# Pass A context-scale bound: the vector and pool steps are reordered within a slot, and the early/late shares of the context splits are rebalanced

A Trainium2 kernel in raw Bass, reviewed for correctness before it was run.

## The reference

~~~python
import numpy as np
import jax
import jax.numpy as jnp
def _softmax(x, axis=-1):
    return jax.nn.softmax(x, axis=axis)
def _gelu(x):
    return jax.nn.gelu(x, approximate=True)
def _silu(x):
    return jax.nn.silu(x)
def _sigmoid(x):
    return jax.nn.sigmoid(x)
def _layernorm(x, axis=-1, eps=1e-05):
    m = jnp.mean(x, axis=axis, keepdims=True)
    v = jnp.var(x, axis=axis, keepdims=True)
    return (x - m) / jnp.sqrt(v + eps)
def _scatter_add(tgt, idx, src, axis=0):
    return tgt.at[idx].add(src)
def _segment_sum(src, seg, n):
    return jax.ops.segment_sum(src, seg, n)
kernel_name = 'mk_xattn_ffn_d2_seqx_r2_6b9350'
def setup_inputs(seed: int=0):
    np.random.seed(seed)
    _w = jnp.asarray
    def _rec_inputs():
        import jax
        import jax.numpy as jnp
        _rk = jax.random.key(seed)
        x = -0.0003929 + 0.9999 * jax.random.normal(jax.random.fold_in(_rk, 1), (8, 512, 2048), jnp.float32)
        _lenS = 512 - jax.random.randint(jax.random.fold_in(_rk, 7), (8,), 0, max(1, 512 // 4) + 1, jnp.int32)
        _lenS2 = 512 - jax.random.randint(jax.random.fold_in(_rk, 8), (8,), 0, max(1, 512 // 4) + 1, jnp.int32)
        _ctx_4096P = jax.random.normal(jax.random.fold_in(_rk, 11), (8, 16, 2048), jnp.float32)
        _ctx_4096c = jax.random.dirichlet(jax.random.fold_in(_rk, 511), 0.3 * jnp.ones((16,), jnp.float32), (8, 512))
        _ctx_4096t = jnp.einsum('bsk,bkd->bsd', _ctx_4096c, _ctx_4096P)
        _ctx_4096t = _ctx_4096t * jax.lax.rsqrt(jnp.mean(jnp.square(_ctx_4096t)) + 1e-12) * 0.953939
        ctx_4096 = 2.81802e-05 + 1.00001 * (_ctx_4096t + 0.3 * jax.random.normal(jax.random.fold_in(_rk, 611), (8, 512, 2048), jnp.float32))
        return (x, ctx_4096)
    x, ctx_4096 = _rec_inputs()
    def _L0_xattn_setup():
        import jax, jax.numpy as jnp
        import numpy as np
        EMB_DIM = 256
        HEADS = 8
        key = jax.random.key(seed)
        kq, kk, kv = jax.random.split(key, 3)
        B, C, N = (8, EMB_DIM, 2048)
        q = jax.random.normal(kq, (B, C, N), dtype=jnp.float32)
        k = jax.random.normal(kk, (B, C, N), dtype=jnp.float32)
        v = jax.random.normal(kv, (B, C, N), dtype=jnp.float32)
        return {'q': q, 'k': k, 'v': v}
    _L0_xattn_all = _L0_xattn_setup()
    _L0_xattn_in = {k: v for k, v in _L0_xattn_all.items() if k in ()}
    del _L0_xattn_all
    def _L0_ffn_setup():
        import jax, jax.numpy as jnp
        import numpy as np
        R = 16
        LORA_ALPHA = 16
        SCALING = LORA_ALPHA / R
        key = jax.random.key(seed)
        kx, kr, ka = jax.random.split(key, 3)
        B, S, D, DO, E = (4, 1024, 2048, 2048, 8)
        x = jax.random.normal(kx, (B, S, D), dtype=jnp.float32)
        bound_r = 1.0 / np.sqrt(D)
        route_w = jax.random.uniform(kr, (E, D), jnp.float32, -bound_r, bound_r)
        bound_a = 1.0 / np.sqrt(D)
        A = jax.random.uniform(ka, (E, R, D), jnp.float32, -bound_a, bound_a)
        kb = jax.random.fold_in(key, 7)
        Bw = jax.random.normal(kb, (E, DO, R), dtype=jnp.float32) * 0.02
        return {'x': x, 'route_w': route_w, 'A': A, 'Bw': Bw}
    _L0_ffn_all = _L0_ffn_setup()
    _L0_ffn_in = {k: v for k, v in _L0_ffn_all.items() if k in ('route_w', 'A', 'Bw')}
    del _L0_ffn_all
    def _L1_xattn_setup():
        import jax, jax.numpy as jnp
        import numpy as np
        key = jax.random.key(seed)
        k1, k2 = jax.random.split(key)
        B, Lq, Lk, D = (16, 512, 1024, 2048)
        query = jax.random.normal(k1, (B, Lq, D), dtype=jnp.float32)
        key_t = jax.random.normal(k2, (B, Lk, D), dtype=jnp.float32)
        return {'query': query, 'key': key_t}
    _L1_xattn_all = _L1_xattn_setup()
    _L1_xattn_in = {k: v for k, v in _L1_xattn_all.items() if k in ()}
    del _L1_xattn_all
    def _L1_ffn_setup():
        import jax, jax.numpy as jnp
        import numpy as np
        RANKS = (8, 16, 32, 64)
        TOPK = 1
        SCALING = 1.0 / 4
        key = jax.random.key(seed)
        ks = jax.random.split(key, 7)
        D_IN, D_OUT, MAX_R, N_RANKS = (2048, 2048, 64, len(RANKS))
        B_, S_ = (4, 1024)
        return {'hidden_states': jax.random.normal(ks[0], (B_, S_, D_IN), jnp.float32), 'W': jax.random.normal(ks[1], (D_OUT, D_IN), jnp.float32) * 0.02, 'b': jax.random.normal(ks[2], (D_OUT,), jnp.float32) * 0.02, 'A': jax.random.normal(ks[3], (MAX_R, D_IN), jnp.float32) * 0.02, 'B': jnp.zeros((D_OUT, MAX_R), jnp.float32) + jax.random.normal(ks[4], (D_OUT, MAX_R), jnp.float32) * 0.02, 'gate_w': jax.random.normal(ks[5], (N_RANKS, D_IN), jnp.float32) * 0.02, 'gate_b': jax.random.normal(ks[6], (N_RANKS,), jnp.float32) * 0.02}
    _L1_ffn_all = _L1_ffn_setup()
    _L1_ffn_in = {k: v for k, v in _L1_ffn_all.items() if k in ('W', 'b', 'A', 'B', 'gate_w', 'gate_b')}
    del _L1_ffn_all
    return {'x': x, 'ctx_4096': ctx_4096, 'L0_ffn_route_w': _L0_ffn_in['route_w'], 'L0_ffn_A': _L0_ffn_in['A'], 'L0_ffn_Bw': _L0_ffn_in['Bw'], 'L1_ffn_W': _L1_ffn_in['W'], 'L1_ffn_b': _L1_ffn_in['b'], 'L1_ffn_A': _L1_ffn_in['A'], 'L1_ffn_B': _L1_ffn_in['B'], 'L1_ffn_gate_w': _L1_ffn_in['gate_w'], 'L1_ffn_gate_b': _L1_ffn_in['gate_b']}
def reference(x, ctx_4096, L0_ffn_route_w, L0_ffn_A, L0_ffn_Bw, L1_ffn_W, L1_ffn_b, L1_ffn_A, L1_ffn_B, L1_ffn_gate_w, L1_ffn_gate_b):
    import jax
    import jax.numpy as jnp
    def _L0_xattn_ref(q, k, v):
        import jax, jax.numpy as jnp
        import numpy as np
        EMB_DIM = 256
        HEADS = 8
        B, C, N = q.shape
        H = HEADS
        dh = C // H
        qh = q.transpose(0, 2, 1).reshape(B, N, H, dh)
        kh = k.transpose(0, 2, 1).reshape(B, N, H, dh)
        vh = v.transpose(0, 2, 1).reshape(B, N, H, dh)
        qh = jax.nn.softmax(qh, axis=3)
        kh = jax.nn.softmax(kh, axis=1)
        kvs = jnp.einsum('bnhd,bnhe->bhde', kh, vh)
        out = jnp.einsum('bnhd,bhde->bnhe', qh, kvs)
        return out.transpose(0, 2, 3, 1).reshape(B, C, N)
    def _L0_ffn_ref(x, route_w, A, Bw):
        import jax, jax.numpy as jnp
        import numpy as np
        R = 16
        LORA_ALPHA = 16
        SCALING = LORA_ALPHA / R
        logits = jnp.einsum('bsd,ed->bse', x, route_w)
        topk_v, topk_idx = jax.lax.top_k(logits, 1)
        E = logits.shape[-1]
        route_weight = jax.nn.one_hot(topk_idx[..., 0], E, dtype=logits.dtype) * topk_v
        h = jnp.einsum('bsd,erd->bser', x, A)
        wh = route_weight[..., None] * h
        out = jnp.einsum('bser,eor->bso', wh, Bw) * SCALING
        return out
    def _L1_xattn_ref(query, key):
        import jax, jax.numpy as jnp
        import numpy as np
        a = jnp.einsum('bqd,bkd->bqk', query, key)
        e = jax.nn.softmax(a, axis=-1)
        c = jnp.einsum('bqk,bkd->bqd', e, key)
        return c
    def _L1_ffn_ref(hidden_states, W, b, A, B, gate_w, gate_b):
        import jax, jax.numpy as jnp
        import numpy as np
        RANKS = (8, 16, 32, 64)
        TOPK = 1
        SCALING = 1.0 / 4
        bsz, seq, d_in = hidden_states.shape
        out = jnp.einsum('bsd,od->bso', hidden_states, W) + b
        x = hidden_states.reshape(-1, d_in)
        scores = x @ gate_w.T + gate_b
        probs = jax.nn.softmax(scores, axis=-1)
        routing_weights, selected = jax.lax.top_k(probs, TOPK)
        routing_weights = routing_weights / jnp.sum(routing_weights, axis=-1, keepdims=True)
        lora_outputs = jnp.stack([x @ A[:r, :].T @ B[:, :r].T for r in RANKS], axis=1)
        sel = jnp.take_along_axis(lora_outputs, selected[:, :, None], axis=1)
        final = jnp.sum(sel * routing_weights[:, :, None], axis=1)
        return out + final.reshape(bsz, seq, -1)
    x = x + _L0_xattn_ref(_layernorm(x, axis=-1), ctx_4096, ctx_4096)
    x = x + _L0_ffn_ref(_layernorm(x, axis=-1), L0_ffn_route_w, L0_ffn_A, L0_ffn_Bw)
    x = x + _L1_xattn_ref(_layernorm(x, axis=-1), ctx_4096)
    x = x + _L1_ffn_ref(_layernorm(x, axis=-1), L1_ffn_W, L1_ffn_b, L1_ffn_A, L1_ffn_B, L1_ffn_gate_w, L1_ffn_gate_b)
    return x
_drawn_inputs = setup_inputs
def setup_inputs(seed=0):
    import zlib
    import numpy as np
    out = dict(_drawn_inputs(seed))
    spreads = {}
    factors = {'L1_ffn_b': 5.379, 'L1_ffn_gate_b': 35.16}
    for name, (base, spread) in spreads.items():
        noise = np.random.default_rng([zlib.crc32(name.encode()), seed]).standard_normal(out[name].shape)
        drawn = base * np.exp(spread * noise) if base else spread * noise
        out[name] = jnp.asarray(drawn.astype(out[name].dtype))
    for name, factor in factors.items():
        out[name] = (out[name] * factor).astype(out[name].dtype)
    return out
~~~

## The kernel before

This version passed the check below.

Parts that the change does not touch are left out, as marked.

~~~python
from contextlib import ExitStack
import concourse.bass as bass
from concourse import mybir
F32 = mybir.dt.float32
F16 = mybir.dt.float16
BF16 = mybir.dt.bfloat16
U32 = mybir.dt.uint32
ALU = mybir.AluOpType
ACT = mybir.ActivationFunctionType
AX_X = mybir.AxisListType.X
P = 128
D = 2048
DC = D // P
ROWS = 512
TPB = ROWS // P
HD = 64
Q = 512
NQ = D // Q
E = 8
R = 16
ER = E * R
EPS = 1e-5
RING = 4
NUM = 2 * HD + 2
NUM_FILLS = [3, 3, 3, 3, 3, 1]
MAXR = 64
NG = 4
RANKS = (8, 16, 32, 64)
AG = MAXR + NG
CTOP = 2.0 ** 14
PS = 4096.0
BIAS_ROW = 2.0 ** 14
XS = 64.0
TOP = 4096.0
# ... lines 35 to 39 left out
class Counted:
    def __init__(self, sem, stages, tiles, slots_per_round, first):
        self.sem, self.stages, self.tiles, self.first = sem, stages, tiles, first
        self.per_round = slots_per_round * sum(k for _, k, _ in stages)
    def _count(self, slot, stage, k):
        total = 0
        for s in range(self.first, slot.n + 1):
            for name, raises, offset in self.stages:
                if s == slot.n and name == stage:
                    total += k
                    return total + slot.rounds * self.per_round
# ... lines 51 to 59 left out
class Banks:
    def __init__(self, nc, ctx, name, filled):
        self.filled = filled
        self.banks = [ctx.enter_context(nc.psum_tensor(f"{name}_bank{k}", [P, Q], F32)) for k in range(RING)]
        self.emptied = [ctx.enter_context(nc.semaphore(f"{name}_emptied{k}")) for k in range(RING)]
# ... lines 65 to 100 left out
def split_product(nc, dst, left, right, blocks, stop=True, before=None, done=0):
    for c in range(done, blocks):
        if before:
            before(c)
        for n, (hl, hr) in enumerate(((0, 0), (0, 1), (1, 0))):
            last = nc.tensor.matmul(dst, left(hl, c), right(hr, c), start=(c == 0 and n == 0),
                                    stop=(stop and c == blocks - 1 and n == 2))
    return last
def wait(eng, sem, value):
    if isinstance(value, int) and value <= 0:
        return
    eng.wait_ge(sem, value)
class Shared:
    def __init__(self, nc, ctx, tiles):
        def sb(name, shape, dt=F32):
            return ctx.enter_context(nc.sbuf_tensor(name, shape, dt))
# ... lines 117 to 126 left out
        self.x_loaded = [ctx.enter_context(nc.semaphore(f"bx_loaded{j}")) for j in range(4)]
        self.ag_loaded = ctx.enter_context(nc.semaphore("bag_loaded"))
def pass_a(nc, ctx, x, c_rows, c_cols, ra, bwt, w, ag, b_up, bias, shared, x3):
# ... lines 130 to 133 left out
    per_round = 2 * TPB
    first = -2
    def sb(name, shape, dt=F32):
        return ctx.enter_context(nc.sbuf_tensor(name, shape, dt))
    def sem(name):
        return ctx.enter_context(nc.semaphore(name))
# ... lines 140 to 194 left out
    def counted(name, stages):
        return Counted(sem(name), stages, tiles, per_round, first)
    T_STAGES = [("expT", 4, 1), ("scores", 1, -2), ("whT", 1, -1), ("probT", 1, -2), ("ln2T", 4, 0), ("ln3T", 4, -1)]
    W_STAGES = [("down", 1, -1), ("num", 6, 0), ("attn1", 4, 0), ("kvs", 1, 1), ("up", 4, -1), ("pv", 4, -2)]
    tbank = Banks(nc, ctx, "t", counted("t_filled", T_STAGES))
    wbank = Banks(nc, ctx, "w", counted("w_filled", W_STAGES))
    steps = counted("steps", [("down", 4, -1), ("num", 6, 0), ("scores", 1, -2), ("attn1", 4, 0),
                              ("kvs", 2, 1), ("up", 4, -1), ("ln1", 4, 1), ("pv", 2, -2)])
    stats_ready = counted("stats_ready", [("attn1", 1, 0), ("up", 1, -1), ("ln1", 1, 1)])
    pool_steps = counted("pool_steps", [("attn1", 2, 0), ("up", 3, -1), ("ln1", 2, 1)])
    high_ready = counted("t_high", [("expT", 4, 1), ("probT", 1, -2), ("ln3T", 4, -1)])
    scan_loaded = counted("scan_loaded", [("scan", 16, 0)])
    scanned = counted("scanned", [("scan", 1, 0)])
    rstd_ready = counted("rstd_ready", [("attn1", 1, 0), ("up", 1, -1), ("ln1", 1, 1)])
    wh_ready = counted("wh_ready", [("down", 1, -1)])
    smax_ready = counted("smax_ready", [("scores", 1, -2)])
    cmax_ready = counted("cmax_ready", [("cexp", 1, 2)])
    cexp_ready = counted("cexp_ready", [("cexp", 1, 2)])
    q_ready = counted("q_ready", [("q", 1, 1)])
    ln2_ready = counted("ln2_ready", [("ln2", 1, 0)])
    ln3_ready = counted("ln3_ready", [("ln3", 1, -1)])
    c_loaded = counted("c_loaded", [("load", 16, 2)])
    x_loaded = [sem(f"x_loaded{j}") for j in range(TPB)]
    x_stored = [sem(f"x_stored{j}") for j in range(TPB)]
    t_loaded = [sem(f"t_loaded{j}") for j in range(NQ)]
    n_loaded = [sem(f"n_loaded{j}") for j in range(NQ)]
    const_loaded = sem("const_loaded")
    const_ready = sem("const_ready")
    ident_blank = sem("ident_blank")
    csums_ready = sem("csums_ready")
    t_high = sem("ctxT_high")
    t_low = sem("ctxT_low")
    n_high = sem("ctxN_high")
    n_low = sem("ctxN_low")
    cbound_ready = sem("cbound_ready")
    gbound_ready = sem("gbound_ready")
    cscale_steps = sem("cscale_steps")
    cscale_ready = sem("cscale_ready")
    ag_loaded = sem("ag_loaded")
    ag_scanned = sem("ag_scanned")
    tmax_blank = sem("tmax_blank")
    up_loaded = sem("up_loaded")
    tmax_ready = sem("tmax_ready")
    gmax_ready = sem("gmax_ready")
    scale_steps = sem("scale_steps")
    w0_loaded = [sem(f"w0_loaded{k}") for k in range(NQ)]
    w_high = sem("w0_high")
    w_low = sem("w0_low")
    kv_blank = sem("kv_blank")
    LN1, LN2, LN3 = 0, 1, 2
    B_EARLY, T_EARLY, N_EARLY = 8, 6, 10
    W_EARLY = 8
    def batch(slot, offset):
        return (slot.n + offset) // TPB + 2 * slot.rounds, (slot.n + offset) % TPB
    def here(slot, offset):
        return 0 <= slot.n + offset < tiles
    with nc.Block() as block:
        @block.sync
        def _(sp):
            def load_cols(b, parity):
                for k in range(NQ):
                    sp.dma_start(ctxT[parity].raw(4 * k, 4), c_cols[bass.ds(b * P, P), k * 4:k * 4 + 4, :]
                                 ).then_inc(t_loaded[k], 16)
            def load_x(b, j):
                sp.dma_start(xt[:, j, :], x[bass.ds(b * ROWS + j * P, P), :]).then_inc(x_loaded[j], 16)
            def stages(slot):
                if here(slot, 2):
                    b, j = batch(slot, 2)
                    if here(slot, 1):
                        tbank.wait_read(sp, "expT", slot, 3)
                    sp.dma_start(crow[:], c_rows[bass.ds(b * ROWS + j * P, P), :]).then_inc(c_loaded.sem, 16)
                if slot.n == first:
                    load_x(0, 0)
                    load_cols(0, 0)
                    sp.dma_start(ra_sb[:], ra).then_inc(const_loaded, 16)
                    sp.dma_start(bwt_sb[:], bwt).then_inc(const_loaded, 16)
                    sp.dma_start(ln2T[:].rearrange("p c a -> p (c a)")[:, 0:DC * AG], ag.rearrange("p c a -> p (c a)")
                                 ).then_inc(ag_loaded, 16)
                    sp.dma_start(work_a[0:MAXR].rearrange("p a b -> p (a b)"), b_up).then_inc(up_loaded, 16)
                    sp.dma_start(work_a[MAXR:MAXR + 1].rearrange("p a b -> p (a b)"), bias).then_inc(up_loaded, 16)
                    for k in range(NQ):
                        sp.dma_start(ctxN.raw(4 * k, 4),
                                     c_rows[0:ROWS, k * Q:(k + 1) * Q].rearrange("(a p) n -> p a n", p=P)
                                     ).then_inc(n_loaded[k], 16)
                if slot.n == 0:
                    load_cols(1, 1)
                b, j = batch(slot, 0)
                if here(slot, 0):
# ... lines 283 to 286 left out
                    sp.dma_start(ln2T[:].rearrange("p c a -> p (c a)")[:, 0:share],
                                 w[bass.ds((slot.n // cuts + slot.rounds * (per_round // cuts)) * P, P),
                                   slot.n % cuts * share:(slot.n % cuts + 1) * share]).then_inc(scan_loaded.sem, 16)
                if slot.n >= TPB and j == 1 and here(slot, TPB):
                    tbank.wait_filled(sp, "scores", slot)
                    load_cols(b + 1, (slot.n // TPB + 1) % 2)
                if slot.n >= TPB and j == 1 and here(slot, 0):
                    for k in range(NQ):
                        wbank.wait_filled(sp, "pv", slot, min(k + 1, NQ - 1))
# ... lines 296 to 298 left out
                if here(slot, -2):
                    bs, js = batch(slot, -2)
                    wbank.wait_read(sp, "pv", slot, NQ - 1)
                    sp.dma_start(x3[bass.ds(bs * ROWS + js * P, P), :], xt[:, js, :]).then_inc(x_stored[js], 16)
                if slot.n > first and here(slot, 2):
                    bl, jl = batch(slot, 2)
                    if here(slot, -2):
                        sp.wait_ge(x_stored[jl], bl * 16)
                    load_x(bl, jl)
                if slot.n == tiles - TPB + 1 and not slot.rounds:
                    tbank.wait_filled(sp, "scores", slot)
                    for c in range(0, DC, 4):
# ... lines 311 to 316 left out
                if j == 2:
                    sp.wait_ge(x_stored[j], batches * 16)
                    sp.dma_start(xt[:, j, 0:DC * AG], ag.rearrange("p c a -> p (c a)")).then_inc(shared.ag_loaded, 16)
            for s in range(first, TPB):
                stages(Slot(s))
            with sp.Fori(0, (batches - 2) // 2) as r:
                for s in range(TPB, 3 * TPB):
                    stages(Slot(s, r))
            for s in range(tiles - TPB, tiles + 2):
                stages(Slot(s))
            for j in range(TPB):
                sp.wait_ge(x_stored[j], batches * 16)
        @block.gpsimd
        def _(pool):
            nc.gpsimd.memset(ident[:], 0.0).then_inc(ident_blank, 1)
            for n, value in enumerate((EPS, -0.5, -1.0, XS)):
                nc.gpsimd.memset(consts[:, n:n + 1], value)
            for e in range(E):
                nc.gpsimd.memset(order8[:, e:e + 1], float(E - e))
            pool.wait_ge(ident_blank, 1)
            nc.gpsimd.affine_select(out=ident[:], in_=ident[:], compare_op=ALU.not_equal, fill=1.0, base=0,
                                    pattern=[[-1, P]], channel_multiplier=1).then_inc(const_ready, 1)
            def layernorm_scale(slot, stage, which):
                base = pool_steps.before(stage, slot)
                one = slice(which, which + 1)
                pool.wait_ge(stats_ready.sem, stats_ready.after(stage, slot))
                nc.gpsimd.tensor_tensor(shift1[:, one], mv[:, which, 0:1], consts[:, 2:3], ALU.mult)
                nc.gpsimd.tensor_tensor(veps[:, one], mv[:, which, 1:2], consts[:, 0:1], ALU.add
                                        ).then_inc(pool_steps.sem, 1)
                pool.wait_ge(pool_steps.sem, base + 1)
                power = rstd3[:] if which == LN3 else rstd[:, one]
                nc.gpsimd.tensor_tensor(power, veps[:, one], consts[:, 1:2], ALU.pow).then_inc(pool_steps.sem, 1)
                pool.wait_ge(pool_steps.sem, base + 2)
                if which == LN3:
                    nc.gpsimd.tensor_tensor(rstd[:, one], power, consts[:, 3:4], ALU.mult).then_inc(pool_steps.sem, 1)
                    pool.wait_ge(pool_steps.sem, base + 3)
                nc.gpsimd.tensor_tensor(shift[:, one], shift1[:, one], rstd[:, one], ALU.mult
                                        ).then_inc(rstd_ready.sem, 1)
            def stages(slot):
                if here(slot, 0):
                    layernorm_scale(slot, "attn1", LN2)
                if here(slot, -1):
                    layernorm_scale(slot, "up", LN3)
                b, j = batch(slot, TPB)
                if j == 2 and here(slot, 2):
                    pool.wait_ge(cbound_ready, b + 1)
                    nc.gpsimd.tensor_tensor(pool_fence[:], consts[:, 0:1], consts[:, 1:2], ALU.mult)
                    nc.gpsimd.partition_all_reduce(gbound[:], cbound[:], P, bass.bass_isa.ReduceOp.absmax
                                                   ).then_inc(gbound_ready, 1)
                if here(slot, 1):
                    layernorm_scale(slot, "ln1", LN1)
                if slot.n == tiles:
                    pool.wait_ge(tmax_ready, 4)
                    nc.gpsimd.partition_all_reduce(gmax[:], tmax[:], P, bass.bass_isa.ReduceOp.absmax
                                                   ).then_inc(gmax_ready, 1)
            for s in range(first, TPB):
                stages(Slot(s))
            with pool.Fori(0, (batches - 2) // 2) as r:
                for s in range(TPB, 3 * TPB):
                    stages(Slot(s, r))
            for s in range(tiles - TPB, tiles + 2):
                stages(Slot(s))
        @block.scalar
        def _(act):
            def empty(stage, slot, dst):
                for k in range(4):
                    tbank.wait_filled(act, stage, slot, k)
                    nc.scalar.activation(dst[:, 4 * k:4 * k + 4, :].rearrange("p a b -> p (a b)"),
                                         tbank.bank(stage, slot, k)[:], ACT.Copy).then_inc(tbank.sem(stage, slot, k), 1)
            def high(stage, slot, dst, fills, scale=1.0):
                for k in range(fills):
                    tbank.wait_filled(act, stage, slot, k)
                    nc.scalar.activation(dst[:, 0, 4 * k:4 * k + 4, :].rearrange("p a b -> p (a b)"),
                                         tbank.bank(stage, slot, k)[:], ACT.Copy, scale=scale
                                         ).then_inc(high_ready.sem, 1)
            def bound_cols(b, p, blocks):
                for c in blocks:
                    if c % 4 == 0:
                        act.wait_ge(t_loaded[c // 4], b * 16 + 16)
                    if c > 1:
                        act.wait_ge(csums_ready, b * DC + c - 1)
                    nc.scalar.activation(ctxT[p].units[:, c % 2, :].bitcast(BF16), ctxT[p].raw(c)[:, 0, :], ACT.Abs,
                                         accum_out=csums[:, c:c + 1]).then_inc(csums_ready, 1)
            def split_cols(b, p, blocks):
# ... lines 401 to 413 left out
            def stages(slot):
# ... lines 415 to 418 left out
                if here(slot, 1):
                    high("expT", slot, expT, 4, scale=PS)
                if j == 3 and here(slot, 1):
                    split_cols(b, p, range(T_EARLY, DC))
                if j == 2 and here(slot, -2):
                    split_rows(b - 1, 1 - p, range(N_EARLY))
                if here(slot, 2) and j == 2 and slot.n > 0:
                    bound_cols(b, p, range(B_EARLY, DC))
                if here(slot, -2):
                    act.wait_ge(smax_ready.sem, smax_ready.after("scores", slot))
# ... lines 429 to 435 left out
                if here(slot, -2):
                    high("probT", slot, probT, 1, scale=PS)
                if j == 2 and here(slot, -2):
                    split_rows(b - 1, 1 - p, range(N_EARLY, NQ * TPB))
                if here(slot, 0):
                    act.wait_ge(rstd_ready.sem, rstd_ready.after("attn1", slot))
                    nc.scalar.activation(work_a[:].rearrange("p a b -> p (a b)"), xt[:, slot.n % TPB, :], ACT.Identity,
                                         scale=rstd[:, LN2:LN2 + 1], bias=shift[:, LN2:LN2 + 1]
                                         ).then_inc(ln2_ready.sem, 1)
                if here(slot, TPB) and slot.n > 0 and j == 1:
                    bound_cols(b, p, range(B_EARLY))
                if here(slot, -1):
                    act.wait_ge(rstd_ready.sem, rstd_ready.after("up", slot))
                    nc.scalar.activation(work_b[:], xt[:, (slot.n - 1) % TPB, :], ACT.Identity,
                                         scale=rstd[:, LN3:LN3 + 1], bias=shift[:, LN3:LN3 + 1]
                                         ).then_inc(ln3_ready.sem, 1)
                if here(slot, 2):
                    par = slot.n % 2
                    act.wait_ge(cmax_ready.sem, cmax_ready.after("cexp", slot))
                    nc.scalar.activation(crow[:], crow[:], ACT.Exp, bias=ncmax[:], accum_out=csum[:, par:par + 1]
                                         ).then_inc(cexp_ready.sem, 1)
                if slot.n == first:
                    bound_cols(0, 0, range(DC))
                if here(slot, 0):
# ... lines 460 to 463 left out
                if here(slot, 1):
                    act.wait_ge(rstd_ready.sem, rstd_ready.after("ln1", slot))
                    nc.scalar.activation(work_b[:], xt[:, (slot.n + 1) % TPB, :], ACT.Exp,
                                         scale=rstd[:, LN1:LN1 + 1], bias=shift[:, LN1:LN1 + 1]
                                         ).then_inc(q_ready.sem, 1)
                if j == 2 and here(slot, 2):
                    split_cols(b, p, range(T_EARLY))
                if slot.n == tiles:
                    act.wait_ge(scale_steps, 8)
                    split_w(range(W_EARLY))
            for s in range(first, TPB):
                stages(Slot(s))
            with act.Fori(0, (batches - 2) // 2) as r:
                for s in range(TPB, 3 * TPB):
                    stages(Slot(s, r))
            for s in range(tiles - TPB, tiles + 2):
                stages(Slot(s))
        @block.vector
        def _(dve):
            def low(stage, slot, dst, fills, scale=None):
                for k in range(fills):
                    dve.wait_ge(high_ready.sem, high_ready.after(stage, slot, k + 1))
                    halves = [dst[:, h, 4 * k:4 * k + 4, :].rearrange("p a b -> p (a b)") for h in range(2)]
                    b = tbank.bank(stage, slot, k)[:]
                    if scale is None:
                        ins = nc.vector.tensor_tensor(halves[1], b, halves[0], ALU.subtract)
                    else:
                        ins = nc.vector.scalar_tensor_tensor(halves[1], b, scale, halves[0], ALU.mult, ALU.subtract)
                    ins.then_inc(tbank.sem(stage, slot, k), 1)
            def add_and_stats(slot, stage, offset, which, between=None):
                xr = xt[:, (slot.n + offset) % TPB, :]
                base = steps.before(stage, slot)
                for k in range(NQ):
                    part = xr[:, k * Q:(k + 1) * Q]
                    wbank.wait_filled(dve, stage, slot, k)
                    nc.vector.tensor_tensor(part, wbank.bank(stage, slot, k)[:], part, ALU.add
                                            ).then_inc(wbank.sem(stage, slot, k), 1)
                if between:
                    between()
                for k in range(NQ):
                    wbank.wait_read(dve, stage, slot, k)
                    nc.vector.bn_stats(st6[:, which, k, :], xr[:, k * Q:(k + 1) * Q]).then_inc(steps.sem, 1)
                dve.wait_ge(steps.sem, base + NQ)
                nc.vector.memset(fence[:], 0.0)
                nc.vector.bn_aggr(mv[:, which, :], st6[:, which, :, :]).then_inc(stats_ready.sem, 1)
            def ctx_scale(b, p):
                dve.wait_ge(csums_ready, b * DC + DC)
                nc.vector.tensor_reduce(cbound[:], csums[:], AX_X, ALU.max).then_inc(cbound_ready, 1)
                dve.wait_ge(gbound_ready, b + 1)
                nc.vector.tensor_scalar(cpow2[:].bitcast(U32), gbound[:].bitcast(U32), 0x7F800000, None,
                                        ALU.bitwise_and).then_inc(cscale_steps, 1)
                dve.wait_ge(cscale_steps, b * 3 + 1)
                nc.vector.tensor_scalar(cpow2c[:], cpow2[:], 2.0 ** -100, None, ALU.max).then_inc(cscale_steps, 1)
                dve.wait_ge(cscale_steps, b * 3 + 2)
                nc.vector.reciprocal(crpow2[:], cpow2c[:]).then_inc(cscale_steps, 1)
                nc.vector.tensor_scalar(unscore[:, p:p + 1], cpow2c[:], 1.0 / (CTOP * XS), None, ALU.mult)
                nc.vector.tensor_scalar(unexp[:, p:p + 1], cpow2c[:], 1.0 / (CTOP * PS), None, ALU.mult)
                dve.wait_ge(cscale_steps, b * 3 + 3)
                nc.vector.tensor_scalar(cscale[:, p:p + 1], crpow2[:], CTOP, None, ALU.mult).then_inc(cscale_ready, 1)
            def split_cols(b, p, blocks):
                for c in blocks:
                    split_low(nc, dve, ctxT[p], c, cscale[:, p:p + 1], t_high, t_low, b * DC)
            def split_rows(b, p, blocks):
                for c in blocks:
                    split_low(nc, dve, ctxN, c, cscale[:, p:p + 1], n_high, n_low, b * DC)
            def w_scale():
                dve.wait_ge(gmax_ready, 1)
                done = 0
                def step(ins):
                    nonlocal done
                    done += 1
                    ins.then_inc(scale_steps, 1)
                    dve.wait_ge(scale_steps, done)
                step(nc.vector.tensor_scalar(pow2[:].bitcast(U32), gmax[:].bitcast(U32), 0x7F800000, None,
                                             ALU.bitwise_and))
                step(nc.vector.tensor_scalar(pow2c[:], pow2[:], 2.0 ** -50, None, ALU.max))
                step(nc.vector.scalar_tensor_tensor(bound2[:, 0:1], pow2c[:, 2:3], 8.0, pow2c[:, 1:2], ALU.mult,
                                                    ALU.mult))
                step(nc.vector.scalar_tensor_tensor(bound2[:, 1:2], pow2c[:, 3:4], 2.0 ** -8, pow2c[:, 0:1], ALU.mult,
                                                    ALU.max))
                step(nc.vector.tensor_tensor(top2[:, 0:1], bound2[:, 0:1], bound2[:, 1:2], ALU.max))
                step(nc.vector.tensor_copy(top2[:, 1:2], pow2c[:, 1:2]))
                step(nc.vector.reciprocal(rtop2[:], top2[:]))
# ... lines 547 to 555 left out
            def stages(slot):
# ... lines 557 to 581 left out
                def splits():
                    if j == 3 and here(slot, 1):
                        split_cols(b, p, range(T_EARLY, DC))
                    if j == 2 and here(slot, -2):
                        split_rows(b - 1, 1 - p, range(N_EARLY))
                if not here(slot, 0):
                    splits()
# ... lines 589 to 601 left out
                            splits()
                        if k + 1 < len(NUM_FILLS):
                            reciprocals(k + 1)
                        dve.wait_ge(steps.sem, base + k + 1)
                        nc.vector.tensor_tensor(work_a[:, c:c + n, :].rearrange("p c (h m) -> p c h m", h=2),
                                                num_block(k)[:, :, 0:2 * HD].rearrange("p c (h m) -> p c h m", h=2),
                                                rden[:, c:c + n, :].unsqueeze(3).broadcast_to([P, n, 2, HD]),
                                                ALU.mult).then_inc(wbank.sem("num", slot, k), 1)
                if here(slot, -2):
                    par = (slot.n - 2) // TPB % 2
                    tbank.wait_filled(dve, "scores", slot)
                    nc.vector.tensor_reduce(nsmax[:], tbank.bank("scores", slot)[:], AX_X, ALU.max, negate=True
                                            ).then_inc(steps.sem, 1)
                    dve.wait_ge(steps.sem, steps.after("scores", slot))
                    nc.vector.tensor_scalar(sbias[:], nsmax[:], unscore[:, par:par + 1], None, ALU.mult
                                            ).then_inc(smax_ready.sem, 1)
                if here(slot, 0):
                    add_and_stats(slot, "attn1", 0, LN2)
                if here(slot, 1):
                    par = (slot.n + 1) % 2
                    base = steps.before("kvs", slot)
                    dve.wait_ge(cexp_ready.sem, cexp_ready.after("cexp", slot.back(1)))
                    nc.vector.reciprocal(rcsum[:], csum[:, par:par + 1]).then_inc(steps.sem, 1)
                    dve.wait_ge(steps.sem, base + 1)
                    pb = (slot.n + 1) // TPB % 2
                    nc.vector.tensor_scalar(rkv[:], rcsum[:], unexp[:, pb:pb + 1], None, ALU.mult).then_inc(steps.sem, 1)
                    dve.wait_ge(steps.sem, base + 2)
                    wbank.wait_filled(dve, "kvs", slot)
                    kvb = wbank.bank("kvs", slot)
                    nc.vector.tensor_scalar(kv[0:HD, par, 0:HD], kvb[0:HD, 0:HD], rkv[0:HD], None, ALU.mult)
                    nc.vector.tensor_scalar(kv[HD:P, par, HD:2 * HD], kvb[HD:P, HD:2 * HD], rkv[HD:P], None, ALU.mult
                                            ).then_inc(wbank.sem("kvs", slot), 1)
                if here(slot, -2):
                    low("probT", slot, probT, 1, scale=PS)
                if here(slot, -1):
                    def splits_late():
                        if j == 2 and here(slot, -2):
                            split_rows(b - 1, 1 - p, range(N_EARLY, NQ * TPB))
                    add_and_stats(slot, "up", -1, LN3, splits_late)
                if here(slot, 2):
                    dve.wait_ge(c_loaded.sem, c_loaded.after("load", slot))
                    nc.vector.tensor_reduce(ncmax[:], crow[:], AX_X, ALU.max, negate=True).then_inc(cmax_ready.sem, 1)
                if here(slot, 0):
                    dve.wait_ge(scan_loaded.sem, scan_loaded.after("scan", slot))
                    col = slot.n + slot.rounds * per_round
                    nc.vector.tensor_reduce(wmax[:, bass.ds(col, 1)],
                                            ln2T[:].rearrange("p c a -> p (c a)")[:, 0:share], AX_X, ALU.max,
                                            apply_absolute_value=True).then_inc(scanned.sem, 1)
                if here(slot, 1):
                    b1, j1 = batch(slot, 1)
                    base = steps.before("ln1", slot)
                    dve.wait_ge(x_loaded[j1], b1 * 16 + 16)
                    for k in range(NQ):
                        nc.vector.bn_stats(st6[:, LN1, k, :], xt[:, j1, k * Q:(k + 1) * Q]).then_inc(steps.sem, 1)
                    dve.wait_ge(steps.sem, base + NQ)
                    nc.vector.memset(fence[:], 0.0)
                    nc.vector.bn_aggr(mv[:, LN1, :], st6[:, LN1, :, :]).then_inc(stats_ready.sem, 1)
                if slot.n == -1:
                    dve.wait_ge(ag_loaded, 16)
                    nc.vector.tensor_reduce(wmax[:, tiles:tiles + 1],
                                            ln2T[:].rearrange("p c a -> p (c a)")[:, 0:DC * AG], AX_X, ALU.max,
                                            apply_absolute_value=True).then_inc(ag_scanned, 1)
                    dve.wait_ge(up_loaded, 32)
                    dve.wait_ge(tmax_blank, 1)
                    for rows, col in ((slice(0, MAXR), 2), (slice(MAXR, MAXR + 1), 3)):
                        nc.vector.tensor_reduce(tmax[rows, col:col + 1], work_a[rows].rearrange("p a b -> p (a b)"),
                                                AX_X, ALU.max, apply_absolute_value=True).then_inc(tmax_ready, 1)
                if j == 2 and here(slot, 2):
                    ctx_scale(b, p)
                if here(slot, -2):
                    par = (slot.n - 2) // TPB % 2
                    base = steps.before("pv", slot)
                    xr = xt[:, (slot.n - 2) % TPB, :]
                    tbank.wait_read(dve, "scores", slot)
                    nc.vector.reciprocal(rprob[:], psum_row[:]).then_inc(steps.sem, 1)
                    dve.wait_ge(steps.sem, base + 1)
                    nc.vector.tensor_scalar(rpv[:], rprob[:], unexp[:, par:par + 1], None, ALU.mult
                                            ).then_inc(steps.sem, 1)
                    dve.wait_ge(steps.sem, base + 2)
                    for k in range(NQ):
                        part = xr[:, k * Q:(k + 1) * Q]
                        wbank.wait_filled(dve, "pv", slot, k)
                        nc.vector.scalar_tensor_tensor(part, wbank.bank("pv", slot, k)[:], rpv[:], part, ALU.mult,
                                                       ALU.add).then_inc(wbank.sem("pv", slot, k), 1)
                if here(slot, -1):
                    low("ln3T", slot, ln3T, 4)
                if j == 2 and here(slot, 2):
                    split_cols(b, p, range(T_EARLY))
                if slot.n == tiles - 1:
                    dve.wait_ge(scanned.sem, tiles)
                    nc.vector.tensor_copy(tmax[:, 1:2], wmax[:, tiles:tiles + 1]).then_inc(tmax_ready, 1)
                    nc.vector.tensor_reduce(tmax[:, 0:1], wmax[:, 0:tiles], AX_X, ALU.max).then_inc(tmax_ready, 1)
                if slot.n == tiles:
                    w_scale()
                    split_w(range(W_EARLY))
            nc.vector.memset(tmax[:], 0.0).then_inc(tmax_blank, 1)
            nc.vector.memset(kv[:], 0.0).then_inc(kv_blank, 1)
            dve.wait_ge(kv_blank, 1)
            nc.vector.memset(kv[0:HD, :, 2 * HD:2 * HD + 1], 1.0)
            nc.vector.memset(kv[HD:P, :, 2 * HD + 1:NUM], 1.0)
            dve.wait_ge(const_ready, 1)
            for s in range(first, TPB):
                stages(Slot(s))
            with dve.Fori(0, (batches - 2) // 2) as r:
# ... lines 706 to 710 left out
        def _(pe):
# ... lines 712 to 718 left out
            def stages(slot):
# ... lines 720 to 763 left out
                if here(slot, 1):
# ... lines 765 to 767 left out
                    def cols_split(c):
                        pe.wait_ge(t_low, c + 1)
                    if j1 == 0 and slot.n > 0:
                        pe.wait_ge(t_low, b1 * DC + DC)
                    b = wbank.take(pe, "kvs", slot)
# ... lines 773 to 782 left out
                if here(slot, -1):
                    tbank.wait_read(pe, "whT", slot)
                    for k in range(NQ):
                        b = wbank.take(pe, "up", slot, k)
                        nc.tensor.matmul(b[:], whT[:], bwt_sb[:, k * Q:(k + 1) * Q], start=True, stop=True
                                         ).then_inc(wbank.filled.sem, 1)
# ... lines 789 to 801 left out
                if here(slot, -1):
                    pe.wait_ge(ln3_ready.sem, ln3_ready.after("ln3", slot))
                    transposed(tbank, "ln3T", slot, lambda c: work_b[:, c * P:(c + 1) * P])
            for s in range(first, TPB):
                stages(Slot(s))
            with pe.Fori(0, (batches - 2) // 2) as r:
# ... lines 808 to 811 left out
def pass_b(nc, ctx, x3, w, shared, gate_b, b_up, bias, out):
    tiles = x3.shape[0] // P
    per_round = 4
    first = -2
    def sb(name, shape, dt=F32):
        return ctx.enter_context(nc.sbuf_tensor(name, shape, dt))
    def sem(name):
        return ctx.enter_context(nc.semaphore(name))
# ... lines 820 to 828 left out
    BIAS_HIGH, BIAS_LOW = MAXR, MAXR + 32
# ... lines 830 to 849 left out
    def counted(name, stages):
        return Counted(sem(name), stages, tiles, per_round, first)
    T_STAGES = [("hmT", 1, 0), ("lnT", 4, 1)]
    W_STAGES = [("down", 1, 0), ("main", 4, 0)]
# ... lines 854 to 879 left out
    def schedule(eng, stages):
        for s in range(first, 4):
            stages(Slot(s))
        with eng.Fori(0, tiles // 4 - 2) as r:
# ... lines 884 to 887 left out
    with nc.Block() as block:
        @block.sync
        def _(sp):
# ... lines 891 to 904 left out
            def stages(slot):
                if here(slot, 2) and slot.n >= 0:
                    j = (slot.n + 2) % 4
                    if slot.n == 0 and not slot.rounds:
                        sp.wait_ge(ag_low, 1)
                    if slot.n == 1 and not slot.rounds:
                        sp.wait_ge(up_low, 1)
                    if here(slot, -2):
# ... lines 913 to 941 left out
        def _(act):
# ... lines 943 to 950 left out
            def stages(slot):
                if here(slot, 0):
                    act.wait_ge(steps.sem, steps.after("gate", slot, 2))
                    nc.scalar.activation(gate[:, 1, :], gate[:, 0, :], ACT.Exp, bias=small[:, 0:1],
                                         accum_out=small[:, 1:2]).then_inc(gexp_ready.sem, 1)
                once = slot.n == 0 and not slot.rounds
                if once:
                    split_w(1)
# ... lines 959 to 988 left out
        def _(dve):
# ... lines 990 to 997 left out
            def stages(slot):
                once = slot.n == 0 and not slot.rounds
                if once:
                    dve.wait_ge(gb_loaded, 16)
# ... lines 1002 to 1080 left out
        def _(pe):
            def main(slot, k):
# ... lines 1083 to 1086 left out
                split_product(nc, b[:], lambda h, c: lnT[:, slot.n % 2, h, c, :], w_half(k), DC, stop=False,
                              before=split_ready if slot.n == 0 and not slot.rounds and k > 0 else None)
                return b
            def lora_up(b, k):
# ... lines 1091 to 1093 left out
            def stages(slot):
                if here(slot, 0):
                    tbank.wait_read(pe, "lnT", slot.back(1), 3)
                    if slot.n == 0 and not slot.rounds:
                        pe.wait_ge(ag_low, 1)
                    b = wbank.take(pe, "down", slot)
# ... lines 1100 to 1106 left out
                    tbank.wait_read(pe, "hmT", slot)
                    if slot.n == 0 and not slot.rounds:
                        pe.wait_ge(up_low, 2)
                        pe.wait_ge(up_blank, 4)
# ... lines 1111 to 1124 left out
def program(nc, x, c_rows, c_cols, ra, bwt, w, ag, gate_b, b_up, bias, out):
    x3 = nc.dram_tensor("x3", x.shape, F32, kind="Internal").ap()
# ... lines 1127 to 1133 left out
def kernel(x, ctx_4096, L0_ffn_route_w, L0_ffn_A, L0_ffn_Bw, L1_ffn_W, L1_ffn_b, L1_ffn_A, L1_ffn_B,
# ... lines 1135 to 1157 left out
    aps = {n: nc.dram_tensor(n, a.shape, F32, kind="ExternalInput").ap() for n, a in arrays.items()}
    out = nc.dram_tensor("out", (rows, D), F32, kind="ExternalOutput").ap()
# ... lines 1160 to 1163 left out
~~~

## The change

The per-batch context scale needs a column-sum bound from the vector engine, a cross-partition maximum on the pool engine, and then a short vector chain. The change separates the bound from `ctx_scale` and issues it before the "up" additions. It also moves the pool reduction ahead of the "up" layernorm scale, so that the slow reduction runs under vector work instead of stalling it. `T_EARLY` and `N_EARLY` move one block each between the early and late split regions to even out the load.

~~~diff
--- before.py
+++ after.py
@@ -241,9 +241,9 @@
     w_high = sem("w0_high")
     w_low = sem("w0_low")
     kv_blank = sem("kv_blank")
     LN1, LN2, LN3 = 0, 1, 2
-    B_EARLY, T_EARLY, N_EARLY = 8, 6, 10
+    B_EARLY, T_EARLY, N_EARLY = 8, 5, 11
     W_EARLY = 8
     def batch(slot, offset):
         return (slot.n + offset) // TPB + 2 * slot.rounds, (slot.n + offset) % TPB
     def here(slot, offset):
@@ -354,16 +354,16 @@
                                         ).then_inc(rstd_ready.sem, 1)
             def stages(slot):
                 if here(slot, 0):
                     layernorm_scale(slot, "attn1", LN2)
-                if here(slot, -1):
-                    layernorm_scale(slot, "up", LN3)
                 b, j = batch(slot, TPB)
                 if j == 2 and here(slot, 2):
                     pool.wait_ge(cbound_ready, b + 1)
                     nc.gpsimd.tensor_tensor(pool_fence[:], consts[:, 0:1], consts[:, 1:2], ALU.mult)
                     nc.gpsimd.partition_all_reduce(gbound[:], cbound[:], P, bass.bass_isa.ReduceOp.absmax
                                                    ).then_inc(gbound_ready, 1)
+                if here(slot, -1):
+                    layernorm_scale(slot, "up", LN3)
                 if here(slot, 1):
                     layernorm_scale(slot, "ln1", LN1)
                 if slot.n == tiles:
                     pool.wait_ge(tmax_ready, 4)
@@ -505,11 +505,12 @@
                     nc.vector.bn_stats(st6[:, which, k, :], xr[:, k * Q:(k + 1) * Q]).then_inc(steps.sem, 1)
                 dve.wait_ge(steps.sem, base + NQ)
                 nc.vector.memset(fence[:], 0.0)
                 nc.vector.bn_aggr(mv[:, which, :], st6[:, which, :, :]).then_inc(stats_ready.sem, 1)
-            def ctx_scale(b, p):
+            def bound(b):
                 dve.wait_ge(csums_ready, b * DC + DC)
                 nc.vector.tensor_reduce(cbound[:], csums[:], AX_X, ALU.max).then_inc(cbound_ready, 1)
+            def ctx_scale(b, p):
                 dve.wait_ge(gbound_ready, b + 1)
                 nc.vector.tensor_scalar(cpow2[:].bitcast(U32), gbound[:].bitcast(U32), 0x7F800000, None,
                                         ALU.bitwise_and).then_inc(cscale_steps, 1)
                 dve.wait_ge(cscale_steps, b * 3 + 1)
@@ -632,8 +633,10 @@
                     nc.vector.tensor_scalar(kv[HD:P, par, HD:2 * HD], kvb[HD:P, HD:2 * HD], rkv[HD:P], None, ALU.mult
                                             ).then_inc(wbank.sem("kvs", slot), 1)
                 if here(slot, -2):
                     low("probT", slot, probT, 1, scale=PS)
+                if j == 2 and here(slot, 2) and slot.n > 0:
+                    bound(b)
                 if here(slot, -1):
                     def splits_late():
                         if j == 2 and here(slot, -2):
                             split_rows(b - 1, 1 - p, range(N_EARLY, NQ * TPB))
@@ -665,8 +668,10 @@
                     dve.wait_ge(tmax_blank, 1)
                     for rows, col in ((slice(0, MAXR), 2), (slice(MAXR, MAXR + 1), 3)):
                         nc.vector.tensor_reduce(tmax[rows, col:col + 1], work_a[rows].rearrange("p a b -> p (a b)"),
                                                 AX_X, ALU.max, apply_absolute_value=True).then_inc(tmax_ready, 1)
+                if slot.n == first:
+                    bound(0)
                 if j == 2 and here(slot, 2):
                     ctx_scale(b, p)
                 if here(slot, -2):
                     par = (slot.n - 2) // TPB % 2
~~~

## The check

The check is the build for the chip, then a run in the instruction-level simulator with its race detector on. The run must end, and the outputs must be finite and agree with the reference within bounds. The ways it can end:

A. it passes
B. a data race: two accesses to the same memory (SBUF, PSUM or DRAM) that nothing orders, a PSUM bank conflict among them
C. a semaphore race: a wait that different increments can meet, or an increment or clear that is not ordered with a wait and can change what the wait sees
D. deadlock or hang: instructions wait on each other for ever, whether the build finds the cycle, the simulator stops, or the run times out
E. NaN or inf turns up in an output or on the way
F. wrong values: finite, but they differ from the reference by more than the check allows
G. a read of memory that was never written or still holds another tile's data, or an access out of bounds
H. the build refuses the kernel: no space, an operand or instruction that the hardware rules do not allow, or a check of the builder such as low-precision accumulation
I. the chip stops the program with an error

## The review, before the run

The riskiest point is the new order of waits between pool and vector in a slot with `j == 2`.

**Engine order.** Vector now runs attn1 stats, kvs, `low("probT")`, `bound(b)`, up stats, ln1 stats, `ctx_scale`. Pool runs attn1 scale, `wait_ge(cbound_ready, b + 1)` and the reduction, up scale, ln1 scale. Each pool wait on another engine is met by a vector step in the same sequence. Had only the pool half moved, pool would have held back "up" until the end of the vector slot, while vector's `low("ln3T")` needs "up". With both moved, `bound` precedes the up stats and no cycle forms.

The visible consumers of the up scale are ACT's `work_b` LN3 activation, PE's `ln3T` at the end of its slot, and vector's `low("ln3T")`. The vector step comes after `bound`. ACT's LN3 activation comes after `high("probT")`. Nothing visible before `bound` depends on them.

**`bound` waits on `csums_ready >= b*DC + DC`.** ACT issues `bound_cols(b, p, range(B_EARLY, DC))` before its `smax_ready` wait, hence before `high("probT")`. Vector has just waited for that in `low("probT")`. For every positive slot with `j == 2`, `here(slot, -2)` holds, so the new position adds no new ACT dependency.

**Trip count.** There are 32 tiles, and slots with `j == 2` and `here(slot, 2)` are -2, 2, then 6 and 10 over three rounds.
- Slot -2 takes `if slot.n == first: bound(0)`, and `slot.n > 0` excludes it from the new site.
- Slot 2 gives b=1, and the loop gives b=2 to 7.
- Slot 30 fails `here(slot, 2)` on vector, ACT and pool alike.
- `bound`, the reduction and `ctx_scale` therefore each run eight times, and `cbound_ready`, `gbound_ready` and `cscale_steps` keep their totals.

**First slot.** ACT's `bound_cols(0, 0, range(DC))` follows its cexp activation. That needs `cmax_ready`, which vector raises before `bound(0)`. Pool has no layernorm work in slot -2.

**Reuse of buffers.**
- `cbound`: vector rewrites it in `bound(b+1)`, after `ctx_scale(b)` waited for `gbound_ready >= b+1`, so the pool read is complete.
- `gbound`: pool rewrites it after `cbound_ready >= b+2`. That increment follows vector's wait for the `cpow2` step that read `gbound`.
- `csums`: ACT writes the next batch after its split of this batch waited for the scale. That chain runs back through `gbound_ready` and `cbound_ready` to the vector read.
- `mv`, `rstd`, `shift`: pool's layernorm order is still attn1, up, ln1. It matches `pool_steps`, `stats_ready` and `rstd_ready`, and neither `bound` nor the reduction raises those counters.

**Split shares.** `T_EARLY` and `N_EARLY` bound complementary ranges on ACT and vector: 5+11 columns and 11+5 row blocks. Every block is split once and in the same sequence on both engines. Row block 10 belongs to load group 2, which blocks 8 and 9 already needed early; group 3 still starts at block 12. Column block 5 moves to the late call. PE waits by block number (`t_low, c + 1`) or for the full batch in the visible code, so the boundary does not enter its counts.

**Scope, build and numerics.** `b` and `p` at the new site are the values that `splits_late` and `ctx_scale` use below it. No operand, shape, allocation or arithmetic changes, so values and finiteness match the passing version.

The least trusted place is the ACT/vector split exchange, since the bodies of the split helpers are not shown. A hidden dependence on the old boundaries 6 and 10 would have to be a literal, and nothing visible suggests one.

Chances: A 93%, B 2%, C 1%, D 2%, E 0.3%, F 0.7%, G 0.5%, H 0.4%, I 0.1%.

Forecast: A

## The result

The version passed the check.

## An earlier try

An earlier version of this change deadlocked:

~~~text
DeadlockException: Deadlock detected!
simulate(): machine quiescent with 71 timeline(s) still parked — deadlock:
  core 0 I-1099: parked on DeviceAcquire { device: Engine { engine: Activation, component: WAIT_STAGE }, role: OTHER, parts: DeviceParts { mask: 65535, mode: 0 } }
  core 0 I-1099: parked on SemWait { wait: SyncWait { sync_type: semaphore, id: 124, ant_name: Some("cmax_ready"), wait_mode: sem_ge_imm, wait_value: Some(1), wait_reg: None }, receive_overhead_ns: 8 }
  core 0 I-1101: parked on DeviceAcquire { device: Engine { engine: Activation, component: WAIT_STAGE }, role: OTHER, parts: DeviceParts { mask: 65535, mode: 0 } }
  core 0 I-1102: parked on DeviceAcquire { device: Engine { engine: Activation, component: WAIT_STAGE }, role: OTHER, parts: DeviceParts { mask: 65535, mode: 0 } }
  core 0 I-1104: parked on DeviceAcquire { device: Engine { engine: Activation, component: WAIT_STAGE }, role: OTHER, parts: DeviceParts { mask: 65535, mode: 0 } }
  core 0 I-1106: parked on DeviceAcquire { device: Engine { engine: Activation, component: WAIT_STAGE }, role: OTHER, parts: DeviceParts { mask: 65535, mode: 0 } }
[cut]
~~~

From that version to this one:

~~~diff
--- before.py
+++ after.py
@@ -500,18 +500,21 @@
                                             ).then_inc(wbank.sem(stage, slot, k), 1)
                 if between:
                     between()
                 for k in range(NQ):
                     wbank.wait_read(dve, stage, slot, k)
                     nc.vector.bn_stats(st6[:, which, k, :], xr[:, k * Q:(k + 1) * Q]).then_inc(steps.sem, 1)
                 dve.wait_ge(steps.sem, base + NQ)
                 nc.vector.memset(fence[:], 0.0)
                 nc.vector.bn_aggr(mv[:, which, :], st6[:, which, :, :]).then_inc(stats_ready.sem, 1)
+            def bound(b):
+                dve.wait_ge(csums_ready, b * DC + DC)
+                nc.vector.tensor_reduce(cbound[:], csums[:], AX_X, ALU.max).then_inc(cbound_ready, 1)
             def ctx_scale(b, p):
                 dve.wait_ge(gbound_ready, b + 1)
                 nc.vector.tensor_scalar(cpow2[:].bitcast(U32), gbound[:].bitcast(U32), 0x7F800000, None,
                                         ALU.bitwise_and).then_inc(cscale_steps, 1)
                 dve.wait_ge(cscale_steps, b * 3 + 1)
                 nc.vector.tensor_scalar(cpow2c[:], cpow2[:], 2.0 ** -100, None, ALU.max).then_inc(cscale_steps, 1)
                 dve.wait_ge(cscale_steps, b * 3 + 2)
                 nc.vector.reciprocal(crpow2[:], cpow2c[:]).then_inc(cscale_steps, 1)
                 nc.vector.tensor_scalar(unscore[:, p:p + 1], cpow2c[:], 1.0 / (CTOP * XS), None, ALU.mult)
@@ -625,21 +628,20 @@
                     nc.vector.tensor_scalar(rkv[:], rcsum[:], unexp[:, pb:pb + 1], None, ALU.mult).then_inc(steps.sem, 1)
                     dve.wait_ge(steps.sem, base + 2)
                     wbank.wait_filled(dve, "kvs", slot)
                     kvb = wbank.bank("kvs", slot)
                     nc.vector.tensor_scalar(kv[0:HD, par, 0:HD], kvb[0:HD, 0:HD], rkv[0:HD], None, ALU.mult)
                     nc.vector.tensor_scalar(kv[HD:P, par, HD:2 * HD], kvb[HD:P, HD:2 * HD], rkv[HD:P], None, ALU.mult
                                             ).then_inc(wbank.sem("kvs", slot), 1)
                 if here(slot, -2):
                     low("probT", slot, probT, 1, scale=PS)
-                if j == 2 and here(slot, 2):
-                    dve.wait_ge(csums_ready, b * DC + DC)
-                    nc.vector.tensor_reduce(cbound[:], csums[:], AX_X, ALU.max).then_inc(cbound_ready, 1)
+                if j == 2 and here(slot, 2) and slot.n > 0:
+                    bound(b)
                 if here(slot, -1):
                     def splits_late():
                         if j == 2 and here(slot, -2):
                             split_rows(b - 1, 1 - p, range(N_EARLY, NQ * TPB))
                     add_and_stats(slot, "up", -1, LN3, splits_late)
                 if here(slot, 2):
                     dve.wait_ge(c_loaded.sem, c_loaded.after("load", slot))
                     nc.vector.tensor_reduce(ncmax[:], crow[:], AX_X, ALU.max, negate=True).then_inc(cmax_ready.sem, 1)
                 if here(slot, 0):
@@ -661,18 +663,20 @@
                     dve.wait_ge(ag_loaded, 16)
                     nc.vector.tensor_reduce(wmax[:, tiles:tiles + 1],
                                             ln2T[:].rearrange("p c a -> p (c a)")[:, 0:DC * AG], AX_X, ALU.max,
                                             apply_absolute_value=True).then_inc(ag_scanned, 1)
                     dve.wait_ge(up_loaded, 32)
                     dve.wait_ge(tmax_blank, 1)
                     for rows, col in ((slice(0, MAXR), 2), (slice(MAXR, MAXR + 1), 3)):
                         nc.vector.tensor_reduce(tmax[rows, col:col + 1], work_a[rows].rearrange("p a b -> p (a b)"),
                                                 AX_X, ALU.max, apply_absolute_value=True).then_inc(tmax_ready, 1)
+                if slot.n == first:
+                    bound(0)
                 if j == 2 and here(slot, 2):
                     ctx_scale(b, p)
                 if here(slot, -2):
                     par = (slot.n - 2) // TPB % 2
                     base = steps.before("pv", slot)
                     xr = xt[:, (slot.n - 2) % TPB, :]
                     tbank.wait_read(dve, "scores", slot)
                     nc.vector.reciprocal(rprob[:], psum_row[:]).then_inc(steps.sem, 1)
                     dve.wait_ge(steps.sem, base + 1)
~~~

## Which parts matter

Each of these was run through the same check:

- the change without its part at lines 245 to 245 (from `B_EARLY, T_EARLY, N_EARLY = 8, 6, 10`) of the kernel before: passed the check
- the change without its part at lines 358 to 359 (from `if here(slot, -1):`) of the kernel before: failed with a data race ("RaceCondition: Single-core race (core 0) / WRITE(shift1) without proper synchronization with prior op READ(shift1) which is Pool instruction #44, but this WRITE is only synchronized with Pool instructions through #43. / Prior Instruction I-576 :  PL TensorTensor wait:S[pool_steps]>=11 out=[dt.float32@shift_set+2:[[3, 128], [1, 1]]] in=[dt.float32@shift1_set+2:[[3, 128], [1, 1]], dt.float32@rstd_set+2:[[3, 128], [1, 1]]] op=AluOpType.mult  update:S[rstd_ready]++1")
- the change without its part at lines 366 to 366 (from `if here(slot, 1):`) of the kernel before: deadlocked ("DeadlockException: Deadlock detected! / simulate(): machine quiescent with 32 timeline(s) still parked — deadlock: /   core 0 I-1022: parked on SemWait { wait: SyncWait { sync_type: semaphore, id: 121, ant_name: Some("rstd_ready"), wait_mode: sem_ge_imm, wait_value: Some(5), wait_reg: None }, receive_overhead_ns: 8 }")

## Why

**First slot: the call that sits late.** In slot -2, `batch(slot, TPB)` gives b=0, j=2, and `here(slot, 2)` holds, so this slot needs a bound.
- On ACT the code order is `act.wait_ge(cmax_ready.sem, ...)`, the Exp on `crow`, then `bound_cols(0, 0, range(DC))`. That last call raises `csums_ready` to 16.
- On vector the order is the `ncmax` reduction, which raises `cmax_ready`, then `if slot.n == first: bound(0)`, which waits for `csums_ready` at 16. Each wait is met by a step that the other engine reaches first.

The earlier try ran the bound under `if j == 2 and here(slot, 2):` alone, above the `ncmax` reduction. Vector then waited for 16 column sums before raising `cmax_ready`, while ACT waited for `cmax_ready` before making those sums. The printed park, `cmax_ready` with `wait_value: Some(1)`, is the ACT half. The vector half is not in the printed part and follows from the code. The guard `slot.n > 0` together with `bound(0)` is the repair. Dropping only `bound(0)` would leave pool waiting for `cbound_ready` at 1 (not run).

**Later slots: the early call.** For slots 2, 6 and 10, ACT runs `bound_cols(b, p, range(B_EARLY, DC))` before its `smax_ready` wait and before `high("probT", ...)`. Vector reaches `bound(b)` after `low("probT", ...)`, which already waits for that ACT step. So the wait on `b * DC + DC` adds no new edge. The calls are b=0 at slot -2, b=1 at slot 2 and b=2 to 7 over three rounds. That is eight, matching pool's `b + 1`.

**Pool order.** Pool now waits for `cbound_ready` before the "up" scale. Vector raises it before the "up" additions, and no visible step above `bound(b)` needs this slot's "up" scale.

**The moved call must exist exactly once.** The two other failing runs show this.
- With the old call kept, "up" ran twice in a slot. By slot 1 the call has base 2+4+2 = 8, so its last wait is 11, the printed `pool_steps]>=11`. The second call finds its semaphore values already reached and rewrites `shift1` with nothing ordering it after the read. The detector reports that.
- With the new call missing, pool in slot 1 has raised `rstd_ready` to 4 through "attn1". Pool's "ln1" call has base 11 with the counter at 8, so it raises 9 and waits for 12 for ever. ACT's "attn1" wait passes at 4, and its following "up" wait needs 5, which is the printed value.

**Buffers.** `cbound` is rewritten only after `gbound_ready` reached b+1. `gbound` is rewritten only after `cbound_ready` reached b+2, which follows vector's wait on the `cpow2` step.

**Split shares.** The run without the constants line passed too. Both settings, 6/10 and 5/11, give complementary ranges, so this part decides nothing about correctness.

**Not settled.** No run moves only the pool call with `bound` left in `ctx_scale`, or only `bound` with the pool call left in place. Nothing shows whether the reordering saves time. The split helpers are partly left out, so their ordering rests on the passing runs.

## On a chip

No run on a chip and no timing is shown, so whether the reduction really overlaps vector work stays open. The Trainium skill's page "GPSIMD Engine Reference" says consecutive Pool instructions do not synchronise the eight cores with each other. By the code, the "up" scale that now follows the reduction uses `mv`, `consts`, `shift1`, `veps`, `rstd3`, `rstd` and `shift`, not `gbound` or `cbound`, so the new order adds no such dependence.

## The review in hindsight

The review forecast a pass, and it passed. The deciding step was the first-slot paragraph: ACT's `bound_cols(0, 0, range(DC))` follows the activation that needs `cmax_ready`, "which vector raises before `bound(0)`". That is the pair on which the earlier try deadlocked. The trip count, with slot -2 excluded from the new site, covered the other half.

One flaw is real but minor. The sentence "Had only the pool half moved, pool would have held back 'up' until the end of the vector slot" sets up a contrast with "no cycle forms" without finishing it. In the kernel before, the bound inside `ctx_scale` also stood above `low("ln3T", ...)` in code order. On the visible lines that arrangement looks like a stall, not a cycle (not run).

The least trust went to the split exchange. The run without the constants part passed as well, while the place where a real attempt failed was the first-slot guard. The review had checked that guard and found it sound.

## What to carry to other kernels

When a wait is moved earlier in an engine's program, walk the prologue trip separately: the producer may sit in another place there, as `bound_cols(0, 0, range(DC))` does behind `cmax_ready`. Compare the order of both engines in that trip before trusting the steady state. When a call that uses counted semaphores moves, check that it runs exactly as often as its counter assumes: here a second copy found its waits already met and raced, and a missing one left later waits short.
